# A change to a kernel

A Trainium2 kernel in raw Bass. Each change is traced through the code before it is run; then its result is given, and at the end why.

## The inputs

From the reference program:

~~~python
kernel_name = 'mk_xattn_ffn_d4_seqx_r8_913e8e'
~~~

The reference program's inputs, by name, type and shape:

~~~text
x: float32 [8, 256, 128]
ctx_1024: float32 [8, 64, 128]
L0_xattn_Wq: float32 [128, 128]
L0_xattn_Wkv: float32 [128, 16]
L0_xattn_Wo: float32 [128, 128]
L0_ffn_norm_g: float32 [128]
L0_ffn_norm_b: float32 [128]
L0_ffn_slot_g: float32 [128]
L0_ffn_slot_b: float32 [128]
L0_ffn_scale: float32 [1]
L0_ffn_slot_embeds: float32 [16, 64, 128]
L0_ffn_Wg: float32 [16, 128, 256]
L0_ffn_bg: float32 [16, 256]
L0_ffn_Wu: float32 [16, 128, 256]
L0_ffn_bu: float32 [16, 256]
L0_ffn_Wd: float32 [16, 256, 128]
L0_ffn_bd: float32 [16, 128]
L1_xattn_w_sim: float32 [384]
L1_xattn_b_sim: float32 [1]
L1_xattn_W_qv: float32 [512, 128]
L1_xattn_b_qv: float32 [128]
L1_ffn_gate_w: float32 [64, 128]
L1_ffn_gate_bias: float32 [64]
L1_ffn_Wg: float32 [64, 88, 128]
L1_ffn_Wu: float32 [64, 88, 128]
L1_ffn_Wd: float32 [64, 128, 88]
L1_ffn_Sg: float32 [176, 128]
L1_ffn_Su: float32 [176, 128]
L1_ffn_Sd: float32 [128, 176]
L2_xattn_Wq_w: float32 [128, 128]
L2_xattn_Wq_b: float32 [128]
L2_xattn_Wk_w: float32 [128, 128]
L2_xattn_Wk_b: float32 [128]
L2_xattn_Wv_w: float32 [128, 128]
L2_xattn_Wv_b: float32 [128]
L2_ffn_router_w: float32 [8, 128]
L2_ffn_w1: float32 [128, 1536]
L2_ffn_w2: float32 [1536, 128]
L3_xattn_Wk: float32 [128, 128]
L3_xattn_Wv: float32 [128, 128]
L3_xattn_bv: float32 [128]
L3_xattn_Wq: float32 [128, 128]
L3_xattn_bq: float32 [128]
L3_xattn_Wo: float32 [128, 128]
L3_xattn_bo: float32 [128]
L3_ffn_w1: float32 [512, 128]
L3_ffn_conv_w: float32 [512, 1, 3]
L3_ffn_conv_b: float32 [512]
L3_ffn_w2: float32 [128, 512]
~~~

## The kernel

This version passes the check below. Parts that the changes do not touch are left out, as marked.

~~~python
from contextlib import ExitStack
import concourse.bass as bass
from concourse import mybir
ALU = mybir.AluOpType
ACT = mybir.ActivationFunctionType
AX = mybir.AxisListType
F32 = mybir.dt.float32
BF16 = mybir.dt.bfloat16
F32R = mybir.dt.float32r
P = 128
B, N, D = 8, 256, 128
C = 64
T = B * N
NT = T // P
TB = N // P
NG = NT // 4
H0, HD = 16, D // 16
E0, S0, F0 = 16, 64, 256
ES = E0 * S0
NC0 = ES // P
E1, I1 = 64, 88
NC1 = E1 * I1 // P
G1 = 8
RG = 4
# ... lines 25 to 35 left out
COL = {name: k for k, name in enumerate(COLS)}
# ... lines 37 to 40 left out
def build_program(nc, A, out):
    with ExitStack() as ctx:
# ... lines 43 to 46 left out
        psum = ctx.enter_context(nc.psum_tensor("psum", [P, 8, 512], F32))
        X = sb("X", [P, NT, D])
        xn = sb("xn", [P, NT, D])
        xnT = sb("xnT", [P, T])
        ctxT = sb("ctxT", [P, B * C])
        ident = sb("ident", [P, P])
# ... lines 53 to 57 left out
        stats = sb("stats", [P, NT, 6])
        mv = sb("mv", [P, NT, 2])
        veps = sb("veps", [P, NT])
        rstd = sb("rstd", [P, NT])
        neghalf = sb("neghalf", [P, NT])
        unused = sb("unused", [P, 1])
        zero = sb("zero", [P, 1])
# ... lines 65 to 78 left out
        gw1 = sb("gw1", [P, E1])
        gbias = sb("gbias", [P, E1])
# ... lines 81 to 97 left out
        selr = sb("selr", [P, RG, P], F32R)
# ... lines 99 to 126 left out
        def bank(k):
            return psum[:, k, :]
# ... lines 129 to 189 left out
        rwb = carve(RG, T)
        silS = carve(2 * NG, 512)
        taken[0] = max(taken[0], in_routing)
        sc1 = carve(NT, E1)
        sfc = carve(NT, E1)
        t1 = carve(NT, E1)
        t2 = carve(NT, E1)
        t3 = carve(NT, E1)
        gs = carve(NT, G1)
        gkeep = carve(NT, G1)
        topg = carve(NT, 8)
        top8 = carve(NT, 8)
        rsum1 = carve(2, NT)
        rw = carve(NT, 2, E1)
        rwr = hh[:, 2:4].rearrange("p k h n -> p (k h n)")
# ... lines 205 to 269 left out
        xh_lo = sem("xh_lo")
# ... lines 271 to 276 left out
        rwr_hi = sem("rwr_hi")
        rwr_lo = sem("rwr_lo")
        x_done = sem("x_done")
        ln_var = sem("ln_var")
        ln_rstd = sem("ln_rstd")
        ln_xn = sem("ln_xn")
        ln_tp = sem("ln_tp")
        ln_xnT = sem("ln_xnT")
# ... lines 285 to 347 left out
        rl_mm = sem("rl_mm")
        rl_sig = sem("rl_sig")
        rw_done = sem("rw_done")
        rw_tp = sem("rw_tp")
# ... lines 352 to 357 left out
        rw_twice = sem("rw_twice")
        rb_mm = sem("rb_mm")
        rb_sb = [sem("rb_sb_act"), sem("rb_sb_dve")]
# ... lines 361 to 400 left out
        def wide(ap, *shape):
            return ap.broadcast_to([P, *shape])
# ... lines 403 to 417 left out
        def shift_row(b):
            return xn[:, bass.ds(b * TB, TB), :].rearrange("p a n -> p (a n)")
        def w1gu(slot):
            return egu[:, slot, 0:2 * P]
# ... lines 422 to 428 stand in the diff
        PAIRS = NT // 2
        cbias = hh[0:C, 3, 0, :]
        share = hh[0:C, 3, 1, 0:P]
# ... lines 432 to 435 left out
        REST = ["wqv", "gw1", "sgT", "suT", "sdT", "wq2", "wk2", "wv2", "rw2", "wq3", "wk3", "wv3", "wo3", "w1f", "w2f"]
        @block.sync
        def _(sp):
            xt = A["x"].rearrange("(t p) d -> p t d", p=P)
            sp.dma_start(X[:, 0:4, :], xt[:, 0:4, :]).then_inc(x_in[0], 16)
# ... lines 441 to 443 left out
            sp.dma_start(X[:, 4:8, :], xt[:, 4:8, :]).then_inc(x_in[1], 16)
            for dst, src in ((ctxTd, A["ctxTd"]), (wv0[:, :], A["wv0"])):
                sp.dma_start(dst, src).then_inc(w_l0, 16)
            for g in range(2, NG):
                sp.dma_start(X[:, 4 * g:4 * g + 4, :], xt[:, 4 * g:4 * g + 4, :]).then_inc(x_in[g], 16)
# ... lines 449 to 455 left out
            sp.dma_start(gbias[:, :], A["gbias"].partition_broadcast(P)).then_inc(w_rest, 16)
# ... lines 457 to 493 left out
            sp.wait_ge(x_done, 4 * NT)
# ... lines 495 to 497 left out
            for g in range(NG):
                sp.wait_ge(x_done, 7 * NT + 4 * g + 4)
                sp.dma_start(ot[:, 4 * g:4 * g + 4, :], X[:, 4 * g:4 * g + 4, :]).then_inc(out_done, 16)
            sp.wait_ge(out_done, 16 * NG)
        @block.gpsimd
        def _(pool):
            step = [0]
            def then(ins):
                step[0] += 1
                ins.then_inc(pool_step, 1)
                pool.wait_ge(pool_step, step[0])
# ... lines 509 to 521 left out
            then(pool.tensor_tensor(rowmask[:, :], headmask[:, 0:H0 // 2], headmask[:, H0 // 2:H0], ALU.add))
            pool.memset(vstrip, 0.0)
            then(pool.memset(ostrip, 0.0))
            for par in range(2):
                for r in range(2):
                    at = 16 * par + HD * r
                    last = pool.memset(ostrip[C * r:C * r + C, par, at:at + HD], 1.0)
            last.then_inc(consts, 1)
            pool.wait_ge(consts, 2)
            pool.tensor_copy(identb[:, :], ident[:, :])
# ... lines 532 to 537 stand in the diff
                    if g >= 1 and not applied_behind(L, g - 1):
                        pool.wait_ge(ln_xn, NG * L + g)
                    if L == 1:
                        pool.wait_ge(ln_tp, g + 1)
                    then(pool.tensor_tensor(xn[:, s, :], X[:, s, :], wide(mv[:, s, 0:1], 4, D), ALU.subtract))
                    pool.tensor_tensor(xn[:, s, :], xn[:, s, :], wide(rstd[:, s].unsqueeze(2), 4, D), ALU.mult).then_inc(ln_xn, 1)
            def gate_up0_low(n, k, f):
                pool.wait_ge(wgu_hi, n + 1)
                pool.tensor_tensor(wgu_pair(f, 1), egu_part(k, f), wgu_pair(f, 0).bitcast(F32), ALU.subtract).then_inc(wgu_lo, 1)
            def experts0_low():
                gate_up0_low(0, 0, 0)
                def shifted(b, j):
# ... lines 550 to 552 left out
                    pool.tensor_tensor(part, part, wide(shift_row(b).unsqueeze(1), 2, N), ALU.subtract).then_inc(pt_shifted, 1)
# ... lines 554 to 563 left out
                with pool.Fori(2, E0 // 2 - 1) as i:
                    expert_pair(i)
                expert_pair(E0 // 2 - 1, True)
                for j in range(4):
                    shifted(B - 1, j)
            def gate_up1_low(c, slot):
                pool.wait_ge(wgu_hi, c + 1 + STEPS0)
                pool.tensor_tensor(wgu[:, slot, 1, :], w1gu(slot), wgu[:, slot, 0, :].bitcast(F32), ALU.subtract).then_inc(wgu_lo, 1)
            def down1_low(c, slot):
                pool.wait_ge(wdn_hi, c + 1)
                pool.tensor_tensor(wdn[:, slot, 1, :], w1dn(slot), wdn[:, slot, 0, :].bitcast(F32), ALU.subtract).then_inc(wdn_lo, 1)
            def hidden1_low(n, s):
                pool.wait_ge(hh_hi, n + 1)
                pool.tensor_tensor(hh[:, s % 4, 1, :], h1[:, s % 2, :], hh[:, s % 4, 0, :].bitcast(F32), ALU.subtract).then_inc(hh_lo, 1)
# ... lines 578 to 590 stand in the diff
                    pool.tensor_tensor(X[:, r, :], X[:, r, :], oT[:, 512 * g:512 * g + 512].rearrange("p (t d) -> p t d", t=4), ALU.add)
                def chunk_group(j, last=False):
                    for s in range(4 * RG):
                        ahead = s // 4 + 1
# ... lines 595 to 606 left out
            def hidden2_low(n):
                pool.wait_ge(hh_hi, DONE1 + n + 1)
                pool.tensor_tensor(hh[:, n % 4, 1, :], h2[:, n % 2, :], hh[:, n % 4, 0, :].bitcast(F32), ALU.subtract).then_inc(hh_lo, 1)
# ... lines 610 to 612 left out
            def quantised_norm():
                def scaled(g):
                    s = slice(4 * g, 4 * g + 4)
                    pool.wait_ge(qi_done, 2 * g + 1)
                    pool.tensor_tensor(qa[:, s, :], xn[:, s, :], wide(qs3[:, s].unsqueeze(2), 4, D), ALU.mult).then_inc(ln_rstd, 1)
                for g in range(NG):
# ... lines 619 to 624 left out
                    pool.tensor_tensor(xn[:, s, :], xn[:, s, :], wide(rstd[:, s].unsqueeze(2), 4, D), ALU.mult).then_inc(ln_xn, 1)
# ... lines 626 to 628 left out
            for L in range(LAYERS):
                if L == 7:
                    pool.wait_ge(x_done, NT * 6)
# ... lines 632 to 704 left out
        def _(act):
            def copy(dst, src):
                return act.activation(dst, src, ACT.Copy)
            def load_table(func):
                act.activation(unused[:, :], epst[:, 0:1], func)
            def ln_evac_group(L, g):
                act.wait_ge(ln_tp, NG * L + g + 1)
                dst = xnT[:, 512 * g:512 * g + 512]
                if L == 1:
                    ins = act.activation(dst, bank(LN_BANKS[1][g]), ACT.Identity, scale=cols[:, COL["norm_g"]:COL["norm_g"] + 1],
                                         bias=cols[:, COL["norm_b"]:COL["norm_b"] + 1])
# ... lines 716 to 729 left out
            def weight_rows(u):
                act.wait_ge(et_ready, u + 1)
                if u >= 2:
                    act.wait_ge(av_ready, u - 1)
                copy(simET[:, u % 2, :], psum[:, 4:6, :].rearrange("p a n -> p (a n)")).then_inc(et_sb, 1)
            token_rows(0)
            queries(0)
            for t in range(NT + 3):
                g = (t + 2) // 4
                if t == 1:
# ... lines 740 to 742 left out
                    for par in range(2):
                        for r in range(2):
                            at = 16 * par + HD * r
# ... lines 746 to 765 left out
            def bexp(k):
# ... lines 767 to 769 left out
                for c in range(2):
                    last = act.activation(qb[:, k % 4, c, :], logit_part(k // 4, 2 * (k % 4) + c, 1).rearrange("p a n -> p (a n)"), ACT.Exp, scale=-1.0,
                                          bias=nmB[:, k % 4, c:c + 1], accum_out=sumB[:, k % 4, c:c + 1])
                last.then_inc(bexp_done, 1)
            def slots_evac(b, hf):
                act.wait_ge(slots_mm, 2 * b + hf + 1)
                act.activation(slotsT[:, 8 * hf:8 * hf + 8, b, :], bank(6 + hf).rearrange("p (e s) -> p e s", s=S0), ACT.Identity,
                               scale=cols[:, COL["norm_g"]:COL["norm_g"] + 1], bias=cols[:, COL["norm_b"]:COL["norm_b"] + 1])\
# ... lines 778 to 802 left out
            def eo_evac(e, k, pairs_out=None):
# ... lines 804 to 806 left out
                act.activation(eoT[:, :, k, :], bank(4 + k).rearrange("p (b s) -> p b s", s=S0), ACT.Identity,
                               bias=ebias[:, bass.ds(e, 1), 4:5].rearrange("p a b -> p (a b)")).then_inc(eo_sb, 1)
# ... lines 809 to 848 left out
            def sim_rows(q):
                act.wait_ge(simT_mm, q + 2)
                act.activation(simT[:, q, :], psum[:, q % 2, 0:N], ACT.Identity, bias=dw2T[:, q:q + 1]).then_inc(simT_sb, 1)
            ln_evac_group(2, 0)
            act.wait_ge(simT_mm, 1)
            act.activation(dw2T, psum[:, 0, 0:B // 2], ACT.Identity, bias=scal[:, 1:2]).then_inc(simT_sb, 1)
# ... lines 855 to 866 left out
            act.activation(bt[0:B, :], psum[0:B, 7, 0:N], ACT.Exp, bias=bsm[0:B, 0:1], accum_out=bsm[0:B, 1:2]).then_inc(bt_exp, 1)
            for hf in range(2):
                act.wait_ge(aT_tp, hf + 1)
                copy(aT[:, 2 * hf:2 * hf + 2, :], bank(4 + hf).rearrange("p (q n) -> p q n", q=2)).then_inc(aT_sb, 1)
            act.wait_ge(bt_tp, 2)
            copy(btT, psum[:, 7, 256:256 + TB * B]).then_inc(btT_sb, 1)
            for g in range(NG):
                act.wait_ge(hq_mm, g + 1)
                copy(hq_part(hqT, g), bank(HQ_BANKS[g]).rearrange("p (q n) -> p q n", q=2)).then_inc(hq_sb, 1)
            act.wait_ge(hc_mm, 1)
# ... lines 877 to 890 stand in the diff
                    act.wait_ge(up_ready, c * NG - NG)
                copy(wgu[:, slot, 0, :], w1gu(slot)).then_inc(wgu_hi, 1)
            def down1_high(c, slot, loaded):
                act.wait_ge(edn_in[slot], loaded)
                if later(c, 2):
                    act.wait_ge(down_done, c * NG - NG)
                copy(wdn[:, slot, 0, :], w1dn(slot)).then_inc(wdn_hi, 1)
# ... lines 898 to 901 left out
                act.activation(sil[:, k, :], bank(k), ACT.Silu).then_inc(nl_done, 1)
            def hidden1_high(n, s):
                act.wait_ge(hid_done, n + 1)
# ... lines 905 to 910 stand in the diff
            copy(selr[:, :, :], sel1)
            for m in range(2 * NG):
# ... lines 913 to 929 stand in the diff
                        silu1(j * (4 * RG) + s, s % 2)
                    ahead = s // 4 + 1
                    weights = not (last and ahead == RG)
                    if later(j, 1) or s:
                        hidden1_high(j * (4 * RG) + (s - 1), s - 1)
                    if s % 4 == 0 and weights:
                        gate_up1_high(j * RG + ahead, ahead % 2, j * (8 * RG) + (8 * E0 + 16 * (ahead // 2) + 16))
                    if s % 4 == 2 and weights:
                        down1_high(j * RG + ahead, ahead % 2, j * (8 * RG) + (8 * E0 + 16 * (ahead // 2) + 16))
# ... lines 939 to 942 left out
            for q in range(NG):
# ... lines 944 to 946 left out
                copy(oT[:, 512 * q:512 * q + 512], bank(4 + q)).then_inc(o1_done, 1)
            def attention_tail(L, base):
# ... lines 949 to 952 left out
                for g in range(NG):
                    act.wait_ge(e2_tp, 2 * base + g + 1)
                    copy(e2T[0:C, 512 * g:512 * g + 512], psum[0:C, 2 + g, :]).then_inc(e2_sb, 1)
# ... lines 956 to 958 left out
            copy(w2r[:, 0], w2all).then_inc(wgu_hi, 1)
            act.wait_ge(x_done, 4 * NT)
            attention_tail(4, 0)
            load_table(ACT.Sigmoid)
            for g in range(NG):
                r = slice(512 * g, 512 * g + 512)
                act.wait_ge(ln_tp, NG * 5 + g + 1)
                copy(xnT[:, r], bank(LN_BANKS[5][g])).then_inc(ln_xnT, 1)
                copy(norm_half(g, 0), bank(LN_BANKS[5][g])).then_inc(xh_hi, 1)
            act.wait_ge(x_done, 5 * NT)
            act.wait_ge(rl_mm, 3)
            act.activation(pr2, psum[:, 0, 256:256 + NT * E2].rearrange("p (t e) -> p t e", e=E2), ACT.Sigmoid).then_inc(rl_sig, 1)
# ... lines 971 to 1043 left out
        def _(dve):
            step = [0]
            def then(ins):
                step[0] += 1
                ins.then_inc(dve_step, 1)
                dve.wait_ge(dve_step, step[0])
            def ln_stats(L, g):
                ts = range(4 * g, 4 * g + 4)
                if L == 0:
                    dve.wait_ge(x_in[g], 16)
                if L > 0:
                    dve.wait_ge(x_done, NT * (L - 1) + 4 * g + 4)
# ... lines 1056 to 1062 left out
                if L == 1:
                    dve.tensor_scalar(veps[:, s], mv[:, s, 1], 1.0 + EPS, EPS * EPS, ALU.mult, ALU.add).then_inc(ln_var, 1)
                else:
                    dve.tensor_scalar(veps[:, s], mv[:, s, 1], EPS, None, ALU.add).then_inc(ln_var, 1)
            def ln_apply(L, g):
                dve.wait_ge(ln_rstd, NG * L + g + 1)
                if g >= 1 and applied_behind(L, g - 1):
                    dve.wait_ge(ln_xn, NG * L + g)
                for t in range(4 * g, 4 * g + 4):
                    last = dve.tensor_scalar(xn[:, t, :], X[:, t, :], mv[:, t, 0:1], rstd[:, t:t + 1], ALU.subtract, ALU.mult)
                last.then_inc(ln_xn, 1)
            def norm_behind(L, t):
                if L == 7 and t == NT - 1:
                    token_low(0)
                if t % 4 == 3:
                    if L == 7 and t // 4 == 2:
                        token_integers(0)
                    ln_stats(L, t // 4)
                    if L == 7 and t // 4 == 3:
                        token_integers(1)
                    if L == 7 and t >= 4:
# ... lines 1084 to 1094 stand in the diff
                dve.wait_ge(xh_hi, E0 + NG * (L // 2 - 1) + g + 1)
                dve.tensor_tensor(norm_half(g, 1), bank(LN_BANKS[L][g]), norm_half(g, 0).bitcast(F32), ALU.subtract).then_inc(xh_lo, 1)
            def output_groups(L, base):
                for g in range(NG):
                    r = slice(4 * g, 4 * g + 4)
                    dve.wait_ge(ffn_tp, base + g + 1)
                    dve.tensor_tensor(X[:, r, :], bank(g).rearrange("p (t d) -> p t d", t=4), X[:, r, :], ALU.add).then_inc(x_done, 4)
# ... lines 1102 to 1105 left out
            def token_scales(g):
                r = slice(4 * g, 4 * g + 4)
                dve.wait_ge(ln_xn, NG * 7 + g + 1)
                then(dve.tensor_reduce(am3[:, r], xn[:, r, :], AX.X, ALU.max, apply_absolute_value=True))
# ... lines 1110 to 1113 left out
            def token_integers(g):
                r = slice(4 * g, 4 * g + 4)
                dve.wait_ge(ln_rstd, NG * 7 + g + 1)
                then(dve.tensor_scalar(qa[:, r, :], qa[:, r, :], MAGIC, MAGIC + 127.0, ALU.add, ALU.min))
                dve.tensor_scalar(qa[:, r, :], qa[:, r, :], MAGIC - 128.0, MAGIC, ALU.max, ALU.subtract).then_inc(qi_done, 1)
# ... lines 1119 to 1122 left out
            def slot_stats():
# ... lines 1124 to 1130 left out
                dve.tensor_scalar(srstd[:, 0, :], smv[:, :, 1], EPS, None, ALU.add).then_inc(se_var, 1)
# ... lines 1132 to 1136 left out
            dve.tensor_tensor(kbd[:, 0], wide(krep[:, 0:C].unsqueeze(1), H0 // 2, C),
                              wide(rowmask[:, :].unsqueeze(2), H0 // 2, C), ALU.mult).then_inc(kbd_done[0], 1)
# ... lines 1139 to 1274 left out
            for t in range(NT):
# ... lines 1276 to 1279 left out
                dve.scalar_tensor_tensor(X[:, t, :], psum[:, 2 + t % 4, 0:D], rinvA[:, t:t + 1], X[:, t, :], ALU.mult, ALU.add)\
                    .then_inc(x_done, 1)
                norm_behind(2, t)
                if t == 1:
                    dve.wait_ge(w_rest, 16 * (len(REST) + 1))
                    dve.tensor_scalar(cw, ctxT[:, :], cols[:, COL["w_sim3"]:COL["w_sim3"] + 1], cols[:, COL["w_sim1"]:COL["w_sim1"] + 1],
                                      ALU.mult, ALU.add).then_inc(cw_done, 1)
                if t == 11:
                    weight_scales()
            for hf in range(2):
# ... lines 1290 to 1295 left out
                dve.tensor_tensor(s1[:, r, :], sim, wide(mx1[:, r].unsqueeze(2), 8, C), ALU.subtract).then_inc(sim_sub, 1)
            for hf in range(2):
# ... lines 1298 to 1301 left out
                dve.tensor_tensor(e1n[:, r, :], e1[:, r, :], wide(rden1[:, r].unsqueeze(2), 8, C), ALU.mult).then_inc(e1_norm, 1)
                if hf == 0:
                    dve.wait_ge(bt_tp, 1)
                    dve.tensor_reduce(bsm[0:B, 0:1], psum[0:B, 7, 0:N], AX.X, ALU.max, negate=True).then_inc(bt_max, 1)
            dve.wait_ge(bt_exp, 1)
            then(dve.reciprocal(bsm[0:B, 2:3], bsm[0:B, 1:2]))
            dve.tensor_scalar(btn[0:B, :], bt[0:B, :], bsm[0:B, 2:3], None, ALU.mult).then_inc(bt_norm, 1)
            for g in range(NG):
                dve.wait_ge(hq_sb, g + 1)
                dve.tensor_tensor(hq_part(xhT, g), hq_part(hqT, g), hq_part(xnT, g), ALU.mult).then_inc(xh_done, 1)
            def folded(b):
                if b == 0:
                    dve.wait_ge(hc_sb, 1)
                dve.scalar_tensor_tensor(wfold[:, b, :], wqv[:, 3, :], hcT[:, b:b + 1], wqv[:, 0, :], ALU.mult, ALU.add).then_inc(wfold_done, 1)
            folded(0)
            folded(1)
            dve.wait_ge(xbias_done, 1)
            for t in range(NT):
                dve.wait_ge(qv_ready, t + 1)
                dve.tensor_tensor(X[:, t, :], psum[:, 3 + t % 3, 0:D], X[:, t, :], ALU.add).then_inc(x_done, 1)
# ... lines 1322 to 1337 stand in the diff
                for k in (2, 1):
                    x0, x1, y = slice(at, at + k), slice(at + k, at + 2 * k), slice(at + 2 * k, at + 3 * k)
                    dve.tensor_tensor(tmp[:, :, 0:k], hi[:, :, x0], hi[:, :, x1], ALU.min)
                    dve.tensor_tensor(tmp[:, :, 4:4 + k], lo[:, :, x0], lo[:, :, x1], ALU.max)
# ... lines 1342 to 1382 stand in the diff
                dve.wait_ge(nl_done, n + 1)
                dve.tensor_tensor(bank(2 + k), bank(2 + k), sil[:, k, :], ALU.mult).then_inc(prod_done, 1)
                dve.wait_ge(prod_done, n + 1)
                if later(n, 2):
                    dve.wait_ge(hh_hi, n - 1)
                    dve.wait_ge(hh_lo, n - 1)
                dve.tensor_tensor(h1[:, k, :], bank(2 + k), rwb[:, s // 4, own], ALU.mult).then_inc(hid_done, 1)
# ... lines 1390 to 1399 left out
            def project(L, base, qb_, kb_, vrow, mm):
# ... lines 1401 to 1403 left out
                else:
                    dve.tensor_scalar(k2T, bank(0), cols[:, kb_:kb_ + 1], None, ALU.add).then_inc(qk2_sb, 1)
# ... lines 1406 to 1410 left out
                dve.tensor_tensor(v2[0:C], psum[0:C, 6:8, :].rearrange("p a (b d) -> p (a b) d", d=D),
                                  rows[0:C, vrow, :].unsqueeze(1).broadcast_to([C, B, D]), ALU.add).then_inc(v2_sb, 1)
            def softmax(base):
                for hf in range(2):
# ... lines 1415 to 1418 left out
                    dve.tensor_tensor(s2[:, r, :], sim, wide(mx2[:, r].unsqueeze(2), 8, C), ALU.subtract).then_inc(sim_sub, 1)
# ... lines 1420 to 1424 left out
            dve.wait_ge(x_done, 4 * NT)
            project(4, 0, COL["q2_b"], COL["k2_b"], ROW["v2_b"], 0)
            softmax(0)
            for t in range(NT):
                dve.wait_ge(av2_ready, t + 1)
                dve.scalar_tensor_tensor(X[:, t, :], psum[:, t % 4, 0:D], rden2[:, t:t + 1], X[:, t, :], ALU.mult, ALU.add)\
                    .then_inc(x_done, 1)
# ... lines 1432 to 1434 left out
            dve.wait_ge(rl_sig, 3)
# ... lines 1436 to 1438 left out
            dve.tensor_tensor(rs2[:, 0, :], best2[:, :, 0], best2[:, :, 1], ALU.add)
            then(dve.memset(best2[:, :, 2:8], 3.0e38))
            dve.tensor_scalar(rs2[:, 0, :], rs2[:, 0, :], 1e-20, None, ALU.add)
            for t in range(NT):
                last = dve.match_replace(rest2[:, t, :], best2[:, t, :], pr2[:, t, :], -3.0e38)
            then(last)
            dve.tensor_tensor(rest2, pr2, rest2, ALU.not_equal)
            then(dve.reciprocal(rs2[:, 1, :], rs2[:, 0, :]))
            then(dve.tensor_tensor(cw2, rest2, pr2, ALU.mult))
            then(dve.tensor_tensor(cw2, cw2, wide(rs2[:, 1, :].unsqueeze(2), NT, E2), ALU.mult))
            then(dve.tensor_copy(cpk[:, :, 0:E2], cw2))
            then(dve.tensor_tensor(cw2, cw2, cpk[:, :, 0:E2], ALU.subtract))
            then(dve.tensor_copy(cpk[:, :, E2:2 * E2], cw2))
            then(dve.tensor_tensor(cw2, cw2, cpk[:, :, E2:2 * E2], ALU.subtract))
            dve.tensor_copy(cpk[:, :, 2 * E2:3 * E2], cw2).then_inc(rw_done, 1)
            layer3_weights()
            for k in range(4):
                dve.wait_ge(rb_mm, NG * RG + 2 * k + 2)
                dve.tensor_copy(cB[:, k // 2, 1024 * (k % 2) + 512:1024 * (k % 2) + 1024], bank(5 + 2 * (k % 2))).then_inc(rb_sb[1], 1)
            for k in range(2):
                dve.wait_ge(rb_sb[k], 2 * RG + 4)
            def weighted2(n):
                dve.wait_ge(up_ready, DONE1 + n + 1)
                if n >= 3:
                    dve.wait_ge(hid_done, DONE1 + n - 2)
                q = n % NG
                dve.scalar_tensor_tensor(v2w[:, n % 3, :], bank(q), 0.0, cB[:, 0 if n < 4 * NG else 1, 512 * q:512 * q + 512], ALU.max, ALU.mult)\
# ... lines 1466 to 1479 left out
            dve.tensor_tensor(cbias[C // 2:C], convB[C // 2:C, 3, :], cbias[C // 2:C].bitcast(F32), ALU.subtract).then_inc(cb_lo, 1)
# ... lines 1481 to 1483 left out
            for t in range(NT):
                dve.wait_ge(av2_ready, NT + t + 1)
                dve.scalar_tensor_tensor(X[:, t, :], psum[:, 4 + t % 4, 0:D], rden2[:, t:t + 1], X[:, t, :], ALU.mult, ALU.add)\
                    .then_inc(x_done, 1)
# ... lines 1488 to 1496 left out
            def integers(q):
# ... lines 1498 to 1501 left out
                dve.tensor_scalar(gi[:, q % 2].rearrange("p c n -> p (c n)"), ga[:, q % 2].rearrange("p t n -> p (t n)"),
                                  MAGIC - 128.0, MAGIC, ALU.max, ALU.subtract).then_inc(gi_done, 1)
            def outputs3(q):
                dve.wait_ge(l2_ready, q + 1)
                for k in range(2):
                    t = 2 * q + k
                    dve.scalar_tensor_tensor(X[:, t, :], psum[:, 7, P * k:P * k + P], rs4[:, t:t + 1], X[:, t, :], ALU.mult, ALU.add)\
                        .then_inc(x_done, 1)
# ... lines 1510 to 1523 left out
        def _(pe):
            def mm(dst, lhsT, rhs, start=True, stop=True):
                return pe.matmul(dst, lhsT=lhsT, rhs=rhs, start=start, stop=stop)
# ... lines 1527 to 1530 left out
            def busy(k, n):
                for _ in range(n):
                    mm(psum[:, k, 0:P], ident[:, :], ident[:, :])
            def ln_transpose(L, g):
                if L in (4, 6):
                    busy(4, 7 if g == 1 else 3 if g else 15)
                pe.wait_ge(ln_xn, NG * L + g + 1)
                into = LN_BANKS[L][g] if L in LN_BANKS else 6 + g % 2
                if g >= 2 and L not in LN_BANKS:
                    pe.wait_ge(ln_xnT, NG * L + g - 1)
# ... lines 1541 to 1548 stand in the diff
            def ln_transposes(L):
                for g in range(NG):
                    ln_transpose(L, g)
            def token_rows(g):
                pe.wait_ge(ln_xn, g + 1)
                for j in range(4):
                    last = pe.transpose(psum[:, 4, P * j:P * j + P], xn[:, 4 * g + j, :], ident[:, :])
                last.then_inc(ln_tp, 1)
            def queries(g):
                pe.wait_ge(ln_xnT, g + 1)
                mm(bank(4), wq0[:, :], xnT[:, 512 * g:512 * g + 512]).then_inc(q_mm, 1)
# ... lines 1560 to 1569 left out
            def weights_T(u, banks):
                for j in range(4 * banks[0], 4 * banks[-1] + 4):
                    last = pe.transpose(psum[:, 4 + j // 4, P * (j % 4):P * (j % 4) + P], simE[:, u % 2, P * j:P * j + P], ident[:, :])
                return last
            def values(u):
# ... lines 1575 to 1580 left out
                for k, w in enumerate((vstrip[:, b], ostrip)):
                    for par in range(2):
                        for j in range(4):
                            own, at = slice(32 * j, 32 * j + 32), P * (2 * j + par)
# ... lines 1585 to 1796 left out
            pe.wait_ge(x_done, NT + 14)
# ... lines 1798 to 1815 left out
            for a in range(TB):
                last = pe.transpose(psum[:, 7, 256 + B * a:256 + B * a + B], btn[0:B, P * a:P * a + P], ident[0:B, 0:B])
            last.then_inc(bt_tp, 1)
            def attended(b):
                q, r = b // 2, b % 2
                pe.wait_ge(aT_sb, q // 2 + 1)
                own = slice(C * r, C * r + C)
# ... lines 1823 to 1826 left out
            for b in range(B):
                attended(b)
            pe.wait_ge(btT_sb, 1)
            for t in range(NT):
# ... lines 1831 to 1836 stand in the diff
                    pe.wait_ge(x_done, 2 * NT + t - 2)
                mm(psum[:, 3 + t % 3, 0:D], hqT[:, P * t:P * t + P], wqv[:, 1, :], True, False)
                mm(psum[:, 3 + t % 3, 0:D], xhT[:, P * t:P * t + P], wqv[:, 2, :], False, False)
            features(0)
            features(1)
            for t in range(NT):
                if t + 2 < NT:
# ... lines 1844 to 1859 stand in the diff
                    pe.wait_ge(sil_s, m - 1)
                mm(psum[0:I1, 3 + c, :], sgT[:, I1 * c:I1 * c + I1], xnT[:, 512 * g:512 * g + 512])
                mm(psum[0:I1, 5 + c, :], suT[:, I1 * c:I1 * c + I1], xnT[:, 512 * g:512 * g + 512]).then_inc(sg_ready, 1)
            def gate_up1(n, s, slot):
# ... lines 1864 to 1876 left out
            def shared_down(g):
                pe.wait_ge(hs_done, 2 * g + 2)
                if g:
                    pe.wait_ge(sil_s, 2 * NG if g > 1 else 2 * NG - 1)
                for j in range(4):
# ... lines 1882 to 1903 stand in the diff
                    if s % 4 == 0:
                        pe.wait_ge(wgu_lo, j * RG + (s // 4 + 1) + STEPS0)
# ... lines 1906 to 1923 stand in the diff
            chunk_group1(NC1 // RG - 1, False, True)
            def outputs1_T(g):
                pe.wait_ge(o1_done, g + 1)
# ... lines 1927 to 1930 left out
                for j in range(4):
                    last = pe.transpose(psum[:, g, P * j:P * j + P], oT[:, 512 * g + P * j:512 * g + P * j + P], ident[:, :])
# ... lines 1933 to 1937 left out
            def project(L, wq_, wk_, wv_):
                mm(bank(0), wk_[:, :], ctxT[:, :]).then_inc(qk2_mm, 1)
                for g in range(NG):
                    pe.wait_ge(ln_xnT, NG * L + g + 1)
                    mm(bank(2 + g), wq_[:, :], xnT[:, 512 * g:512 * g + 512]).then_inc(qk2_mm, 1)
# ... lines 1943 to 1959 left out
            pe.wait_ge(x_done, 4 * NT)
            project(4, wq2, wk2, wv2)
            scores(0)
            for t in range(NT):
                b = t // TB
                pe.wait_ge(e2_sb, max(t // 4 + 1, 2 if t == 3 else 1))
                if t >= 4:
                    pe.wait_ge(x_done, 4 * NT + t - 3)
# ... lines 1968 to 1970 left out
            for g in range(NG + 1):
                if g < NG:
                    ln_transpose(5, g)
                if g >= 1:
                    pe.wait_ge(ln_xnT, 5 * NG + g)
                    pe.wait_ge(x_done, 5 * NT - 3)
                    for t in range(4 * g - 4, 4 * g):
                        last = mm(psum[:, 0, 256 + E2 * t:256 + E2 * t + E2], xnT[:, P * t:P * t + P], rw2[:, :])
            last.then_inc(rl_mm, 1)
            pe.wait_ge(x_done, 5 * NT)
            def up2(n):
# ... lines 1982 to 1986 left out
                else:
                    pe.wait_ge(xh_lo, E0 + NG + q + 1)
                if n == 0:
                    busy(1, 4)
                    pe.wait_ge(rl_sig, 3)
# ... lines 1992 to 1999 left out
            def combine_rows2():
                pe.wait_ge(rw_done, NG + 1)
                for q in range(2):
# ... lines 2003 to 2005 left out
                    last.then_inc(rw_tp, 1)
                busy(6, 6)
                pe.wait_ge(pool_made, 3)
                pe.wait_ge(rw_sb, 2)
                for k in range(2 * NG):
                    e, q = k // NG, k % NG
                    if e:
                        pe.wait_ge(rb_sb[q % 2], 2 * RG + q // 2 + 1)
                    mm(bank(4 + q), sel2[0:3 * E2, e, :], cT[0:3 * E2, 512 * q:512 * q + 512]).then_inc(rb_mm, 1)
                for q in range(2):
                    pe.wait_ge(rb_sb[q], 2 * RG + 4)
                busy(7, 12)
            def outputs2_T(g):
                pe.wait_ge(o2_sb, g + 1)
                for j in range(4):
                    last = pe.transpose(psum[:, g, P * j:P * j + P], o2T[:, 512 * g + P * j:512 * g + P * j + P], ident[:, :])
                last.then_inc(ffn_tp, 1)
# ... lines 2023 to 2033 left out
            pe.wait_ge(x_done, 6 * NT)
# ... lines 2035 to 2045 left out
            for t in range(NT):
# ... lines 2047 to 2049 left out
                if t >= 4:
                    pe.wait_ge(x_done, 6 * NT + t - 3)
# ... lines 2052 to 2059 left out
            def first3(t):
                g, at = t // 4, (N + 2) * (t // 2) + P * (t % 2)
# ... lines 2062 to 2179 left out
~~~

## The check

Each version is built for the chip and then run in the instruction-level simulator with its race detector on. The run must end, and the outputs must be finite and agree with the reference within bounds. A version can fail by a data race, a semaphore race, a deadlock, NaN or inf, wrong values, a read of memory that it has not written, or a refusal by the build. The simulator fills memory that was never written with NaN and refuses most reads of bytes that still belong to an earlier tile.

## Change 1, to the kernel above

~~~diff
--- before.py
+++ after.py
@@ -422,7 +422,10 @@
         def w1dn(slot):
             return edn[:, slot, 0:P]
         SD_BANKS = (7, 5, 4, 6)
-        LN_BANKS = {1: (2, 3, 3, 3), 3: (6, 7, 2, 6), 5: (6, 7, 5, 4)}
+        ROW_BANKS = (0, 1, 6, 7)
+        def row_bank(e, q):
+            return q if q < 2 else 4 + (2 * e + q) % 4
+        LN_BANKS = {1: (2, 3, 3, 3), 3: (6, 7, 2, 7), 5: (6, 7, 5, 4)}
         UNITS2, DONE1 = NC2 * NG, UNITS1
         def w2part(half, c, part):
             return w2r[:, half, c, P * part:P * part + P]
@@ -532,6 +535,11 @@
             def ln_power(L, g):
                 s = slice(4 * g, 4 * g + 4)
                 pool.wait_ge(ln_var, NG * L + g + 1)
+                if L == 3:
+                    pool.tensor_tensor(stats[:, s, 0], wide(zero[:, :], 4), mv[:, s, 0], ALU.subtract)
+                    then(pool.tensor_tensor(rstd[:, s], veps[:, s], neghalf[:, s], ALU.pow))
+                    pool.tensor_tensor(veps[:, s], stats[:, s, 0], rstd[:, s], ALU.mult).then_inc(ln_rstd, 1)
+                    return
                 pool.tensor_tensor(rstd[:, s], veps[:, s], neghalf[:, s], ALU.pow).then_inc(ln_rstd, 1)
                 if applied_behind(L, g):
                     pool.wait_ge(ln_rstd, NG * L + g + 1)
@@ -578,13 +586,19 @@
             def experts1_low():
                 gate_up1_low(0, 0)
                 down1_low(0, 0)
-                for m in range(2 * NG):
+                def shared_hidden(m):
                     pool.wait_ge(sil_s, m + 1)
                     pool.tensor_tensor(uS[0:I1, m, :], uS[0:I1, m, :], silS[0:I1, m, :], ALU.mult).then_inc(hs_done, 1)
-                for q in range(NG):
+                def weights_twice(q):
                     r = slice(4 * q, 4 * q + 4)
                     pool.wait_ge(rw_done, q + 1)
                     pool.tensor_copy(rw[:, r, 1, :], rw[:, r, 0, :]).then_inc(rw_twice, 1)
+                for m in range(2 * NG):
+                    shared_hidden(m)
+                    if m in (3, 4):
+                        weights_twice(m - 3)
+                for q in range(2, NG):
+                    weights_twice(q)
                 for g in range(NG):
                     pool.wait_ge(sd_sb, g + 1)
                     r = slice(4 * g, 4 * g + 4)
@@ -877,14 +891,18 @@
             copy(hcT, psum[:, 7, 288:288 + B]).then_inc(hc_sb, 1)
             load_table(ACT.Sigmoid)
             for g in range(NG):
+                act.wait_ge(ln_rstd, NG * 3 + g + 1)
+                for t in range(4 * g, 4 * g + 4):
+                    last = act.activation(xn[:, t, :], X[:, t, :], ACT.Identity, scale=rstd[:, t:t + 1], bias=veps[:, t:t + 1])
+                last.then_inc(ln_xn, 1)
                 r = slice(512 * g, 512 * g + 512)
                 act.wait_ge(ln_tp, NG * 3 + g + 1)
                 copy(xnT[:, r], bank(LN_BANKS[3][g])).then_inc(ln_xnT, 1)
                 copy(norm_half(g, 0), bank(LN_BANKS[3][g])).then_inc(xh_hi, 1)
-            act.wait_ge(x_done, 3 * NT)
-            for hf in range(2):
-                act.wait_ge(rl_mm, hf + 1)
-                act.activation(sc1[:, 8 * hf:8 * hf + 8, :], bank(hf).rearrange("p (t e) -> p t e", e=E1), ACT.Sigmoid).then_inc(rl_sig, 1)
+                if g % 2:
+                    hf = g // 2
+                    act.wait_ge(rl_mm, hf + 1)
+                    act.activation(sc1[:, 8 * hf:8 * hf + 8, :], bank(hf).rearrange("p (t e) -> p t e", e=E1), ACT.Sigmoid).then_inc(rl_sig, 1)
             def gate_up1_high(c, slot, loaded):
                 act.wait_ge(egu_in[slot], loaded)
                 if later(c, 2):
@@ -905,6 +923,9 @@
                 if later(n, 4):
                     act.wait_ge(down_done, n - 3)
                 copy(hh[:, s % 4, 0, :], h1[:, s % 2, :]).then_inc(hh_hi, 1)
+            def weights_high(q):
+                act.wait_ge(rw_tp, q + 1)
+                copy(rwr[:, 512 * q:512 * q + 512], bank(ROW_BANKS[q])).then_inc(rwr_hi, 1)
             gate_up1_high(0, 0, 8 * E0 + 16)
             down1_high(0, 0, 8 * E0 + 16)
             act.wait_ge(pool_made, 2)
@@ -913,17 +934,27 @@
                 act.wait_ge(sg_ready, m + 1)
                 act.activation(silS[0:I1, m, :], psum[0:I1, 3 + m % 2, :], ACT.Silu)
                 copy(uS[0:I1, m, :], psum[0:I1, 5 + m % 2, :]).then_inc(sil_s, 1)
-            for g in range(NG):
+                if m == 5:
+                    for q in range(2):
+                        weights_high(q)
+            def weight_row(e, q, k):
+                act.wait_ge(rb_mm, k + 1)
+                copy(rwb[:, e, 512 * q:512 * q + 512], bank(row_bank(e, q))).then_inc(rb_sb[0], 1)
+            def shared_out(g):
                 act.wait_ge(sd_ready, g + 1)
                 copy(oT[:, 512 * g:512 * g + 512], bank(SD_BANKS[g])).then_inc(sd_sb, 1)
+            for g in range(NG):
+                shared_out(g)
+                if g >= 1:
+                    for e in ((0, 1), (2,), (3,))[g - 1]:
+                        for q in range(2):
+                            weight_row(e, q, 2 * e + q)
             silu1(0, 0)
             silu1(1, 1)
-            for q in range(NG):
-                act.wait_ge(rw_tp, q + 1)
-                copy(rwr[:, 512 * q:512 * q + 512], bank(4 + q)).then_inc(rwr_hi, 1)
-            for k in range(2 * RG):
-                act.wait_ge(rb_mm, 2 * k + 1)
-                copy(rwb[:, k // 2, 1024 * (k % 2):1024 * (k % 2) + 512], bank(4 + 2 * (k % 2))).then_inc(rb_sb[0], 1)
+            for q in range(2, NG):
+                weights_high(q)
+            for e in range(RG):
+                weight_row(e, 2, 2 * RG + 2 * e)
             def chunk_group1(j, last=False):
                 for s in range(4 * RG):
                     if later(j, 1) or s >= 2:
@@ -1084,11 +1115,10 @@
                         token_scales(t // 4 - 1)
                 if L == 7:
                     return
+                if L == 3:
+                    return
                 if t % 4 == 1 and t >= 4 and not applied_behind(L, t // 4 - 1):
                     ln_apply(L, t // 4 - 1)
-                if t == NT - 1 and L == 3:
-                    norm_low(3, 0)
-                    norm_low(3, 1)
                 if t == NT - 1 and L != 1:
                     ln_apply(L, NG - 1)
             def norm_low(L, g):
@@ -1322,16 +1352,18 @@
                 if t % 2 == 0 and t // 2 + 2 < B:
                     folded(t // 2 + 2)
                 norm_behind(3, t)
-            def routing():
-                for hf in range(2):
-                    r = slice(8 * hf, 8 * hf + 8)
-                    dve.wait_ge(rl_sig, hf + 1)
-                    last = dve.tensor_tensor(sfc[:, r, :], sc1[:, r, :], wide(gbias[:, :].unsqueeze(1), 8, E1), ALU.add)
-                then(last)
-                v = sfc.rearrange("p t (g j) -> p (t g) j", j=8)
-                hi = t1.rearrange("p t (g j) -> p (t g) j", j=8)
-                lo = t2.rearrange("p t (g j) -> p (t g) j", j=8)
-                tmp = t3.rearrange("p t (g j) -> p (t g) j", j=8)
+                if t == 13:
+                    norm_low(3, 0)
+            norm_low(3, 1)
+            def routing(hf):
+                r = slice(8 * hf, 8 * hf + 8)
+                ts = range(8 * hf, 8 * hf + 8)
+                dve.wait_ge(rl_sig, hf + 1)
+                then(dve.tensor_tensor(sfc[:, r, :], sc1[:, r, :], wide(gbias[:, :].unsqueeze(1), 8, E1), ALU.add))
+                v = sfc[:, r, :].rearrange("p t (g j) -> p (t g) j", j=8)
+                hi = t1[:, r, :].rearrange("p t (g j) -> p (t g) j", j=8)
+                lo = t2[:, r, :].rearrange("p t (g j) -> p (t g) j", j=8)
+                tmp = t3[:, r, :].rearrange("p t (g j) -> p (t g) j", j=8)
                 dve.tensor_tensor(hi[:, :, 0:4], v[:, :, 0:4], v[:, :, 4:8], ALU.max)
                 then(dve.tensor_tensor(lo[:, :, 0:4], v[:, :, 0:4], v[:, :, 4:8], ALU.min))
                 at = 0
@@ -1342,41 +1374,49 @@
                     then(dve.tensor_tensor(hi[:, :, y], hi[:, :, x0], hi[:, :, x1], ALU.max))
                     then(dve.tensor_tensor(lo[:, :, y], tmp[:, :, 0:k], tmp[:, :, 4:4 + k], ALU.max))
                     at += 2 * k
-                then(dve.tensor_tensor(gs.rearrange("p t g -> p (t g)"), hi[:, :, at], lo[:, :, at], ALU.add))
-                for t in range(NT):
+                then(dve.tensor_tensor(gs[:, r, :].rearrange("p t g -> p (t g)"), hi[:, :, at], lo[:, :, at], ALU.add))
+                if hf == 0:
+                    norm_low(3, 2)
+                for t in ts:
                     last = dve.max(topg[:, t, :], gs[:, t, :])
                 then(last)
-                then(dve.memset(topg[:, :, 4:8], 3.0e38))
-                for t in range(NT):
+                then(dve.memset(topg[:, r, 4:8], 3.0e38))
+                for t in ts:
                     last = dve.match_replace(gkeep[:, t, :], topg[:, t, :], gs[:, t, :], -3.0e38)
                 then(last)
-                then(dve.scalar_tensor_tensor(t1.rearrange("p t (g j) -> p (t g) j", j=8),
-                                              wide(gkeep.rearrange("p t g -> p (t g)").unsqueeze(2), NT * G1, 8), -3.0e38,
-                                              sfc.rearrange("p t (g j) -> p (t g) j", j=8), ALU.is_equal, ALU.mult))
-                for t in range(NT):
+                if hf == 0:
+                    norm_low(3, 3)
+                then(dve.scalar_tensor_tensor(t1[:, r, :].rearrange("p t (g j) -> p (t g) j", j=8),
+                                              wide(gkeep[:, r, :].rearrange("p t g -> p (t g)").unsqueeze(2), 8 * G1, 8), -3.0e38,
+                                              sfc[:, r, :].rearrange("p t (g j) -> p (t g) j", j=8), ALU.is_equal, ALU.mult))
+                if hf == 1:
+                    weights_low(0)
+                    weights_low(1)
+                for t in ts:
                     last = dve.max(top8[:, t, :], t1[:, t, :])
                 then(last)
-                for t in range(NT):
+                for t in ts:
                     last = dve.match_replace(t2[:, t, :], top8[:, t, :], t1[:, t, :], -3.0e38)
                 then(last)
-                then(dve.scalar_tensor_tensor(t3, t2, -3.0e38, sc1, ALU.is_equal, ALU.mult))
-                then(dve.tensor_reduce(rsum1[:, 0, :], t3, AX.X, ALU.add))
-                then(dve.tensor_scalar(rsum1[:, 0, :], rsum1[:, 0, :], 1e-20, 0.4, ALU.add, ALU.mult))
-                then(dve.reciprocal(rsum1[:, 1, :], rsum1[:, 0, :]))
-                for q in range(NG):
-                    r = slice(4 * q, 4 * q + 4)
-                    dve.tensor_tensor(rw[:, r, 0, :], t3[:, r, :], wide(rsum1[:, 1, r].unsqueeze(2), 4, E1), ALU.mult).then_inc(rw_done, 1)
-            norm_low(3, 2)
-            norm_low(3, 3)
-            routing()
-            for q in range(NG):
+                then(dve.scalar_tensor_tensor(t3[:, r, :], t2[:, r, :], -3.0e38, sc1[:, r, :], ALU.is_equal, ALU.mult))
+                then(dve.tensor_reduce(rsum1[:, 0, r], t3[:, r, :], AX.X, ALU.add))
+                then(dve.tensor_scalar(rsum1[:, 0, r], rsum1[:, 0, r], 1e-20, 0.4, ALU.add, ALU.mult))
+                then(dve.reciprocal(rsum1[:, 1, r], rsum1[:, 0, r]))
+                for q in (2 * hf, 2 * hf + 1):
+                    s = slice(4 * q, 4 * q + 4)
+                    dve.tensor_tensor(rw[:, s, 0, :], t3[:, s, :], wide(rsum1[:, 1, s].unsqueeze(2), 4, E1), ALU.mult).then_inc(rw_done, 1)
+            def weights_low(q):
                 r = slice(512 * q, 512 * q + 512)
                 dve.wait_ge(rwr_hi, q + 1)
-                dve.tensor_tensor(rwr[E1:P, r], psum[E1:P, 4 + q, :], rwr[E1:P, r].bitcast(F32), ALU.subtract).then_inc(rwr_lo, 1)
-            for k in range(2 * RG):
-                dve.wait_ge(rb_mm, 2 * k + 2)
-                dve.tensor_copy(rwb[:, k // 2, 1024 * (k % 2) + 512:1024 * (k % 2) + 1024], bank(5 + 2 * (k % 2))).then_inc(rb_sb[1], 1)
-            dve.wait_ge(rb_sb[0], 2 * RG)
+                dve.tensor_tensor(rwr[E1:P, r], psum[E1:P, ROW_BANKS[q], :], rwr[E1:P, r].bitcast(F32), ALU.subtract).then_inc(rwr_lo, 1)
+            routing(0)
+            routing(1)
+            weights_low(2)
+            weights_low(3)
+            for e in range(RG):
+                dve.wait_ge(rb_mm, 2 * RG + 2 * e + 2)
+                dve.tensor_copy(rwb[:, e, 1536:2048], bank(row_bank(e, 3))).then_inc(rb_sb[1], 1)
+            dve.wait_ge(rb_sb[0], 3 * RG)
             def hidden1(n, s):
                 k, own = s % 2, slice(512 * (s % 4), 512 * (s % 4) + 512)
                 dve.wait_ge(up_ready, n + 1)
@@ -1541,8 +1581,8 @@
                 if L == 1:
                     pe.wait_ge(ln_xnT, NG + g) if g >= 2 else pe.wait_ge(sim_used, NT)
                 if L == 3 and g == 3:
-                    pe.wait_ge(ln_xnT, NG * L + 1)
-                    pe.wait_ge(xh_lo, 1 + E0)
+                    pe.wait_ge(ln_xnT, NG * L + 2)
+                    pe.wait_ge(xh_lo, 2 + E0)
                 for j in range(4):
                     last = pe.transpose(psum[:, into, P * j:P * j + P], xn[:, 4 * g + j, :], ident[:, :])
                 last.then_inc(ln_tp, 1)
@@ -1831,6 +1871,12 @@
                 b, a = t // TB, t % TB
                 last = mm(psum[:, 7, 288 + b:289 + b], xn[:, t, :], btT[:, B * a + b:B * a + b + 1], a == 0, a == TB - 1)
             last.then_inc(hc_mm, 1)
+            def router_logits(g):
+                pe.wait_ge(ln_xnT, 3 * NG + g + 1)
+                for t in range(4 * g, 4 * g + 4):
+                    last = mm(psum[:, t // 8, E1 * (t % 8):E1 * (t % 8) + E1], xnT[:, P * t:P * t + P], gw1[:, :])
+                if g % 2:
+                    last.then_inc(rl_mm, 1)
             def features(t):
                 pe.wait_ge(xh_done, t // 8 * 2 + 2)
                 if t >= 3:
@@ -1844,16 +1890,10 @@
                     features(t + 2)
                 pe.wait_ge(wfold_done, t // TB + 1)
                 mm(psum[:, 3 + t % 3, 0:D], xnT[:, P * t:P * t + P], wfold[:, t // TB, :], False, True).then_inc(qv_ready, 1)
-            for g in range(NG + 1):
-                if g < NG:
-                    ln_transpose(3, g)
-                if g >= 1:
-                    pe.wait_ge(ln_xnT, 3 * NG + g)
-                    for t in range(4 * g - 4, 4 * g):
-                        last = mm(psum[:, t // 8, E1 * (t % 8):E1 * (t % 8) + E1], xnT[:, P * t:P * t + P], gw1[:, :])
-                    if g % 2 == 0:
-                        last.then_inc(rl_mm, 1)
-            pe.wait_ge(x_done, 3 * NT)
+                if t == 11:
+                    ln_transpose(3, 0)
+                if t == 13:
+                    router_logits(0)
             def shared_gate_up(m):
                 g, c = m // 2, m % 2
                 if m >= 2:
@@ -1882,22 +1922,27 @@
                     for c in range(SH1):
                         last = mm(psum[:, SD_BANKS[g], P * j:P * j + P], uS[0:I1, 2 * g + c, P * j:P * j + P], sdT[:, c, :], c == 0, c == SH1 - 1)
                 last.then_inc(sd_ready, 1)
-            def routing_rows():
+            def weights_T(q):
+                pe.wait_ge(rw_twice, q + 1)
+                for j in range(4):
+                    last = pe.transpose(psum[:, ROW_BANKS[q], P * j:P * j + P], rw[:, 4 * q + j].rearrange("p k e -> p (k e)"), ident[:, :])
+                last.then_inc(rw_tp, 1)
+            def weight_rows(e, hf):
+                for q in (2 * hf, 2 * hf + 1):
+                    pe.wait_ge(rwr_lo, q + 1 if e else 2 * hf + 2)
+                    if hf == 0 and e:
+                        pe.wait_ge(rb_sb[0], 2 * e + q - 1)
+                    if hf and e >= 2:
+                        pe.wait_ge(rb_sb[q - 2], (2 * RG if q == 2 else 0) + e - 1)
+                    mm(bank(row_bank(e, q)), selr[:, e, :], rwr[:, 512 * q:512 * q + 512]).then_inc(rb_mm, 1)
+            def last_rows():
                 pe.wait_ge(sd_sb, NG)
-                for q in range(NG):
-                    pe.wait_ge(rw_twice, q + 1)
-                    for j in range(4):
-                        last = pe.transpose(psum[:, 4 + q, P * j:P * j + P], rw[:, 4 * q + j].rearrange("p k e -> p (k e)"), ident[:, :])
-                    last.then_inc(rw_tp, 1)
-                for k in range(NG * RG):
-                    e, q = k // NG, k % NG
-                    if e >= 1:
-                        pe.wait_ge(rb_sb[q % 2], 2 * e + q // 2 - 1)
-                    else:
-                        pe.wait_ge(rwr_lo, q + 1)
-                    mm(bank(4 + q), selr[:, e, :], rwr[:, 512 * q:512 * q + 512]).then_inc(rb_mm, 1)
-                for q in range(NG):
-                    pe.wait_ge(rb_sb[q % 2], 2 * RG + q // 2 - 1)
+                for q in (2, 3):
+                    weights_T(q)
+                for e in range(RG):
+                    weight_rows(e, 1)
+                pe.wait_ge(rb_sb[0], 3 * RG)
+                pe.wait_ge(rb_sb[1], RG)
             def chunk_group1(j, first=False, last=False):
                 for s in range(4 * RG):
                     slot = s // 4 % 2
@@ -1906,18 +1951,37 @@
                     gate_up1(j * (4 * RG) + s, s, slot)
                     if first and s < 3:
                         if s == 1:
-                            routing_rows()
+                            last_rows()
                         continue
                     if s % 4 == 3:
                         pe.wait_ge(wdn_lo, j * RG + (s // 4 + 1))
                     down1(j * (4 * RG) + (s - 3), s - 3, slot if s % 4 == 3 else 1 - slot, first and s < 7, last and s == 4 * RG - 1)
-            for m in range(2 * NG):
-                if m == 0:
-                    pe.wait_ge(xh_lo, NG + E0)
+            ln_transpose(3, 1)
+            pe.wait_ge(x_done, 3 * NT)
+            shared_gate_up(0)
+            router_logits(1)
+            pe.wait_ge(xh_lo, E0 + 1)
+            shared_gate_up(1)
+            ln_transpose(3, 2)
+            router_logits(2)
+            ln_transpose(3, 3)
+            router_logits(3)
+            for m in range(2, 2 * NG):
+                if m == 6:
+                    pe.wait_ge(rl_sig, 2)
+                    weights_T(0)
+                    weights_T(1)
                 shared_gate_up(m)
-            for g in range(NG):
-                shared_down(g)
-            pe.wait_ge(rl_sig, 2)
+            pe.wait_ge(xh_lo, E0 + NG)
+            shared_down(0)
+            shared_down(1)
+            weight_rows(0, 0)
+            weight_rows(1, 0)
+            shared_down(2)
+            weight_rows(2, 0)
+            shared_down(3)
+            weight_rows(3, 0)
+            pe.wait_ge(rb_sb[0], 2 * RG)
             chunk_group1(0, True)
             with pe.Fori(1, NC1 // RG - 1) as j:
                 chunk_group1(j)
~~~

### Trace

1. Hunks in order.
- Helpers: ROW_BANKS, `row_bank(e, q)`, and LN_BANKS[3][3] goes from 6 to 7.
- Pool `ln_power`, L=3: stats, rstd and veps now hold -mean, the power and -mean·rstd; `ln_rstd` comes from the third op.
- Pool `experts1_low`: `weights_twice` 0 and 1 move between shared units (`sil_s`, `rw_done`, `rw_twice`).
- ACT: applies the L=3 norm into xn (`ln_xn`), and takes each sigmoid half inside the loop (`rl_mm`, `rl_sig`).
- ACT: `weights_high` uses ROW_BANKS; `weight_row` increments `rb_sb[0]`.
- DVE: no `ln_apply` for L=3; routing is split in halves, with `norm_low` and `weights_low` inside; the rows at q=3 increment `rb_sb[1]`.
- PE: the L=3 transposes, router logits, shared units and weight rows are interleaved (banks 0-7, `rb_mm`, `rw_tp`).

2. Pool op legality. `wide(zero[:, :], 4)` spreads [P,1] to [P,4], all in SBUF. The third op reads stats from the first op, and only the second goes through `then`. The GPSIMD page of the Trainium skill says consecutive Pool instructions do not synchronise different cores, yet each core works its own 16 partitions. Here every read is of a core's own partitions, so that hazard across cores does not apply, and the wait in `then` after the second op orders the third op's read behind the first op. The line that fills `zero` is left out.

3. Is xn overwritten while layer 2 still reads it? ACT reaches its loop after `act.wait_ge(hc_mm, 1)`, and hc_mm follows the last PE matmul with xn as operand. X group g is final because `ln_rstd` follows the statistics, which follow DVE's X writes. Closed on the printed lines.

4. Is xnT overwritten early? `ln_transpose(3, 0)` stands at t=11, after the xnT matmuls of t=0..3. `features(13)` in the same trip waits `xh_done` ≥ 13//8·2+2 = 4, so DVE's reads for xhT are over too. ACT's copy of columns 0:512 waits `ln_tp`, behind both. Group 1 is transposed after the loop. What norm_half overlays is left out.

5. Layer norm banks. Group 0 uses 6, group 1 uses 7, group 2 uses 2, group 3 uses 7 again. Group 3 waits `ln_xnT` 14 and `xh_lo` E0+2, and the latter follows ACT's second copy through `xh_hi`. `shared_gate_up(1)` writes bank 6 after `xh_lo` E0+1. `shared_gate_up(0)` writes 3 and 5 after x_done 3·NT. `shared_down(0)` on bank 7 is behind `xh_lo` E0+NG.

6. Could the new loops lock in layer 3? ACT at g=1 waits rl_mm 1; PE gives it from `router_logits(1)`, which needs ln_xnT 14, already issued by ACT. `ln_transpose(3, 2)` needs ln_xn 15, issued after that sigmoid. `weights_T(0)` at m=6 needs rw_twice 1: Pool needs sil_s 4 and rw_done 1, and DVE's `routing(0)` needs only xh_hi up to E0+4. ACT at m=5 waits rw_tp 2, which PE issues before unit 6. There is no cycle.

7. Weight rows in layer 3. hf=0 order is e0q0, e0q1, e1q0 and so on, and `weight_row` waits k+1 with k=2e+q. PE reuses bank q after `rb_sb[0]` ≥ 2e+q-1: e=1,q=0 waits 1; e=3,q=1 waits 6. Both name the previous row of that bank. For hf=1 the q=2 banks are 6,4,6,4 and q=3 banks 7,5,7,5; e=2 waits `rb_sb[0]` ≥ 9 and `rb_sb[1]` ≥ 1, e=3 waits 10 and 2. The final waits are 12 and 4. ACT gives 8+4 = 12 and DVE gives 4, so layer 3 itself passes. rwr slots 2 and 3 of hh are rewritten only after the rows are read, through DVE's wait for rb_mm 16 and `hid_done`.

8. Do later users of these semaphores agree with the new totals? rb_mm still ends at 16, and layer 5 uses `NG * RG + 2 * k + 2`, base 16. rw_done and rw_twice still give 4. rb_sb does not stay put: the removed loops ran `for k in range(2 * RG)` on each engine, giving 8 and 8. Now the totals are 12 for `rb_sb[0]` and 4 for `rb_sb[1]`.

9. Layer 5 is untouched: `pe.wait_ge(rb_sb[q % 2], 2 * RG + q // 2 + 1)` and `pe.wait_ge(rb_sb[q], 2 * RG + 4)` keep base 8. Trip by trip through `combine_rows2`:
- k=0..3 (e=0): matmuls into banks 4, 5, 6, 7, no rb_sb wait.
- k=4 (e=1, q=0): the wait is `rb_sb[0]` ≥ 9. The semaphore has stood at 12 since layer 3, so it passes at once. PE writes bank 4 again. The first row in bank 4 is still to be evacuated into cB.
- k=5 (q=1): the wait is `rb_sb[1]` ≥ 9. It stands at 4, and DVE's layer 5 loop `for k in range(4)` can lift it to 8 at most. It is never met.

10. Who reads bank 4? DVE reads `bank(5 + 2 * (k % 2))`, so banks 5 and 7 only. The `rb_sb[0]` evacuation of banks 4 and 6 lies in left-out lines, but DVE's wait on `rb_sb[0]` at 2·RG+4, with the cB columns DVE does not write, shows it as the other engine's half. Between k=0 and k=4 PE has no wait but this stale one, so nothing orders the second write of bank 4 behind that read. The PSUM page of the Trainium skill states that a TensorE write and another engine's access in the same bank and quadrant collide, and the hardware does not arbitrate. The same holds on every schedule.

11. Could unseen lines repair the count of `rb_sb[1]`? In the passing version 8+4 = 12 meets the last wait exactly, so an additional hidden increment is not needed there. DVE itself would also stop at `dve.wait_ge(rb_sb[k], 2 * RG + 4)` for k=1, at 8.

12. Weighing. Layer 3 should run through. In layer 5 two faults of one origin follow: PE overwrites bank 4 at k=4 unordered with its evacuation, then PE stops for ever at k=5. The overwrite is met first, since the evacuation can proceed and meets a bank PE has already been free to rewrite. The expected report is a data race on PSUM bank 4, with a deadlock as the close second if the detector says nothing by then.

Verdict before the run: it fails with a data race (chance of passing: 3 in 100).

### Result

The version failed with a data race.

~~~text
PsumBankConflict: PSUM bank conflict (core 0): Activation READ(psum) and the earlier PE WRITE(psum) both use PSUM bank 4, partitions 0-31, and nothing orders them: the earlier instruction is PE instruction #3180 and engine Activation is only synchronized with PE instructions through #3176.
Prior Instruction I-7876 :  PE Matmult wait:S[rb_sb_act]>=9 out=[dt.float32@psum_set+2048:[[4096, 128], [1, 512]]] in=[dt.bfloat16@arena_set+1472:[[50680, 24], [1, 512]], dt.bfloat16@arena_set+43328:[[50680, 24], [1, 128]]] start_tensor_calc=True stop_tensor_calc=True tile_size=(32, 128) tile_position=(0, 0)  update:S[rb_mm]++1
Current Instruction I-2126 : ACT Activation wait:S[rb_mm]>=17 out=[dt.float32@arena_set+1760:[[25340, 128], [1, 512]]] in=[dt.float32@psum_set+2048:[[4096, 128], [1, 512]], 0, 1, 0] func=ActivationFunctionType.Copy  update:S[rb_sb_act]++1
~~~

## Trying a fix

Step 10 found this: PE #3180, k=4, waits `rb_sb_act` ≥ 9, already 12, before ACT's bank 4 read releases it; ACT knows only #3176. A repair must restore 8 per semaphore, which also cures step 9's stall and suits any unseen wait on base 8.

~~~diff
--- before.py
+++ after.py
@@ -940,5 +940,5 @@
             def weight_row(e, q, k):
                 act.wait_ge(rb_mm, k + 1)
-                copy(rwb[:, e, 512 * q:512 * q + 512], bank(row_bank(e, q))).then_inc(rb_sb[0], 1)
+                copy(rwb[:, e, 512 * q:512 * q + 512], bank(row_bank(e, q))).then_inc(rb_sb[q % 2], 1)
             def shared_out(g):
                 act.wait_ge(sd_ready, g + 1)
@@ -1417,5 +1417,5 @@
                 dve.wait_ge(rb_mm, 2 * RG + 2 * e + 2)
                 dve.tensor_copy(rwb[:, e, 1536:2048], bank(row_bank(e, 3))).then_inc(rb_sb[1], 1)
-            dve.wait_ge(rb_sb[0], 3 * RG)
+            dve.wait_ge(rb_sb[0], 2 * RG)
             def hidden1(n, s):
                 k, own = s % 2, slice(512 * (s % 4), 512 * (s % 4) + 512)
@@ -1932,7 +1932,7 @@
                     pe.wait_ge(rwr_lo, q + 1 if e else 2 * hf + 2)
                     if hf == 0 and e:
-                        pe.wait_ge(rb_sb[0], 2 * e + q - 1)
+                        pe.wait_ge(rb_sb[q], e)
                     if hf and e >= 2:
-                        pe.wait_ge(rb_sb[q - 2], (2 * RG if q == 2 else 0) + e - 1)
+                        pe.wait_ge(rb_sb[q - 2], RG + e - 1)
                     mm(bank(row_bank(e, q)), selr[:, e, :], rwr[:, 512 * q:512 * q + 512]).then_inc(rb_mm, 1)
             def last_rows():
@@ -1942,6 +1942,6 @@
                 for e in range(RG):
                     weight_rows(e, 1)
-                pe.wait_ge(rb_sb[0], 3 * RG)
-                pe.wait_ge(rb_sb[1], RG)
+                pe.wait_ge(rb_sb[0], 2 * RG)
+                pe.wait_ge(rb_sb[1], 2 * RG)
             def chunk_group1(j, first=False, last=False):
                 for s in range(4 * RG):
@@ -1982,5 +1982,6 @@
             shared_down(3)
             weight_rows(3, 0)
-            pe.wait_ge(rb_sb[0], 2 * RG)
+            pe.wait_ge(rb_sb[0], RG)
+            pe.wait_ge(rb_sb[1], RG)
             chunk_group1(0, True)
             with pe.Fori(1, NC1 // RG - 1) as j:
~~~

Rows at q=0 and q=2 give `rb_sb[0]` 8, rows at q=1 and q=3 give `rb_sb[1]` 8, so layer 5's waits hold again. New risk: ACT and DVE both raise `rb_sb[1]`. DVE's four increments need PE's hf=1 rows, issued after PE waited for ACT's four, so no semaphore race follows. Every bank reuse still counts its previous row. A fault later than layer 5, in unprinted lines, is the main doubt. Chance of passing: 88 in 100.

The patched version passed the check.

The passing run confirms that the two totals of 8 make layer 5's waits count its own copies. The patch cures the fault; no overlap is given up, since the last row that each changed wait needs is the same as before, and ACT copies its rows in order. "must restore 8" is too strong: layer 5 waits based on 12 and 4 would count those copies too. Sharing `rb_sb[1]` between ACT and DVE passed the detector; the patched version was not run on a chip.

## Why change 1 failed

A wait that guards the reuse of a bank must ask for a count that the semaphore cannot reach before the read of that bank has finished; the code's arithmetic gives this rule. Before the change the base equalled both totals, so the wait meant ACT's first layer 5 copy.

A chip could meet the same fault (not run): the PSUM page says a TensorE write and a ScalarE read in one bank and quadrant at the same time collide without arbitration, and nothing in the failing version keeps them apart.

The trace in hindsight. Steps 8 to 10 decided it, and their figures hold when recounted.

Step 6 is false where it says "`routing(0)` needs only xh_hi up to E0+4": `routing(hf)` begins with `dve.wait_ge(rl_sig, hf + 1)`, so it needs `rl_sig` 1 too. ACT gives that at g=1, so the finding of no cycle stands.

Step 10 inferred ACT's evacuation of bank 4 from left-out lines; the message confirms it by naming ACT's READ. The hang of step 9 was not reached in the run, but the code settles it: at most 4 + 4 = 8 against 9. Step 11 is false where it says that DVE would stop at `dve.wait_ge(rb_sb[k], 2 * RG + 4)` with a count of 8: PE stops before k=5 with `rb_mm` at 21, so DVE stops earlier, at its third layer 5 copy, which waits for `rb_mm` 22, with `rb_sb[1]` at 6. In the patched version `rb_sb[1]` enters layer 5 at 8, so DVE's first copy there meets the 9. The layer 3 doubts of steps 2 and 4 rested partly on left-out lines; the patched version passed with those hunks kept.

To carry over. When a change alters how many increments a semaphore receives, as when work is divided anew between engines, recount its final value and compare it with every later phase's wait that carries the old total as its base, in code the change does not touch.
